# A change to a kernel

A Trainium2 kernel in raw Bass. Each change is traced through the code before it is run; then its result is given, and at the end why.

## The inputs

From the reference program:

~~~python
kernel_name = 'mk_adaln_ffn_d2_seqx_r8_3db213'
~~~

The reference program's inputs, by name, type and shape:

~~~text
x: float32 [128, 32, 256]
itok_B_0_7: int32 [128]
fside_8xS_0: float32 [8, 32]
itok_B_0_6: int32 [128]
L0_cond_weights: float32 [8, 32, 32]
L0_ffn_gate_w: float32 [8, 256]
L0_ffn_w1: float32 [8, 176, 256]
L0_ffn_w2: float32 [8, 256, 176]
L0_ffn_w3: float32 [8, 176, 256]
L0_ffn_sw1: float32 [352, 256]
L0_ffn_sw2: float32 [256, 352]
L0_ffn_sw3: float32 [352, 256]
L1_cond_W: float32 [256, 256]
L1_cond_A: float32 [8, 16, 256]
L1_cond_Bm: float32 [8, 256, 16]
L1_cond_scalings: float32 [8]
L1_ffn_w_gating: float32 [2, 256, 1024]
L1_ffn_w_linear: float32 [1024, 256]
~~~

## The kernel

This version passes the check below. Parts that the changes do not touch are left out, as marked.

~~~python
from contextlib import ExitStack
import numpy as np
import concourse.bass as bass
from concourse import mybir
F32 = mybir.dt.float32
F32R = mybir.dt.float32r
BF16 = mybir.dt.bfloat16
F16 = mybir.dt.float16
F8 = mybir.dt.float8e4
I32 = mybir.dt.int32
ALU = mybir.AluOpType
ACT = mybir.ActivationFunctionType
AX = mybir.AxisListType
P = 128
BATCH, CH, D = 128, 32, 256
TOK = BATCH * CH
TILES = TOK // P
GT = 4
GTOK = GT * P
GROUPS = TILES // GT
BPT = P // CH
E, INNER = 8, 176
SHARED = 2 * INNER
REST = INNER - P
LO_AT = 64
SC = 118
SCH = [(0, SC), (SC, SC), (2 * SC, SHARED - 2 * SC)]
KC = D // P
HID = 1024
HC = HID // P
SLOT_TILES = 2 * TILES + E
PAIRS = SLOT_TILES // 2
USED_TILES = 2 * TILES + E - 1
WORDS = SLOT_TILES // 8
W_STEPS = PAIRS // 2 - 2
WG_COLS = KC * 2 * HID // W_STEPS
WL_COLS = HC * D // W_STEPS
L1_PARTS = 4
WARM = 40
EARLY = GROUPS - 2
ENTRIES = 2 * TILES
FIRST_LANES = 36
POOL_WEIGHTS = 2
POOL_PLACES = 28
MASKED = -1e30
TROW = CH + 1
C_ID, C_LOW, C_BLK, _, C_ADAPTER, _, C_DESC, C_EXCL, C_J = 0, 128, 256, 260, 261, 262, 264, 272, 336
C_PACK = C_J + P
C_TOKEN = C_PACK + SLOT_TILES
C_COLS = C_TOKEN + TILES
MIDDLE = TOK // 2
FP8_MAX = 240.0
COND = ((0, 1), (2, 3))
LAST = ((0, 2, 6), (2, 3, 7), (3, 4, 5))
def tiles_of(i):
    return min(2, USED_TILES - 2 * i)
def adaln_ffn(nc, front_in, adapters, consts, table, x, gate, sw13, sw2, rw13, rw2, l1w, scal, wgate, wlin, out, kept, slots_out):
# ... lines 58 to 62 left out
    with ctx:
        base = [(nc.sbuf_base + 63) // 64 * 64]
        def at(name, shape, dt, place=None):
            place = base if place is None else place
            size = int(np.prod(shape[1:])) * mybir.dt.size(dt)
            t = nc.alloc_sbuf_tensor_at(name, shape, dt, offset=place[0])
            place[0] += (size + 63) // 64 * 64
            return t
        def sem(name):
            return ctx.enter_context(nc.semaphore(name))
        def psum(name, shape, dt=F32):
            return ctx.enter_context(nc.psum_tensor(name, shape, dt))
        cst = at("cst", [P, C_COLS], F32)
        xres = at("xres", [P, TILES, D], F32)
# ... lines 77 to 80 left out
        tword = at("tword", [1, WORDS], I32)
        early = [base[0]]
        tabr = at("tabr", [P, TROW, E], F32, early)
        hot = at("hot", [P, TILES, E], F32, early)
        wrow = at("wrow", [P, TILES, TROW], F32, early)
        prod = at("prod", [P, GT, TROW, E], F32, early)
        early[0] = base[0] + 4 * KC * SHARED * 4
        front = at("front", [P, TILES + E + BPT], I32, early)
        xtr_last = at("xtr_last", [P, GT, D], F32, early)
        bd = at("bd", [P, 2, GT, BPT, CH], F32, early)
        gatew = at("gatew", [P, KC, E], F32, early)
        scl = at("scl", [P, 1], F32, early)
        idi = at("idi", [P, BATCH], I32, early)
        w13h = at("w13h", [P, E, KC * SHARED], F32R)
        assert early[0] <= base[0], (early[0], base[0])
        w13l = at("w13l", [P, E, KC * SHARED], F32R)
        swst = at("swst", [P, KC * 2 * SHARED], F32, [base[0]])
        sw2st = at("sw2st", [P, 3 * D], F32, [base[0] + 8 * KC * SHARED])
# ... lines 99 to 114 left out
        sw13h = at("sw13h", [P, KC, 2 * SHARED], F32R, top)
        sw13l = at("sw13l", [P, KC, 2 * SHARED], F32R, top)
        sw2h = at("sw2h", [SC, 3, D], F32R, top)
# ... lines 118 to 146 left out
        def xtr_of(g):
            return xtr[:, g] if g < GROUPS - 1 else xtr_last[:, :, :]
        def xT_of(g):
            return xtT[:, g] if g < GROUPS - 1 else xtT_last[:, :, :]
        def x_hi_of(i):
            return xsh[:, i % 2 if i <= EARLY else 0]
        def x_lo_of(i):
            return xtL[:, i] if i < EARLY else xsh[:, 1] if i == EARLY else xtL_last[:, :, :]
        def hidden(name, place):
            return (at("sil" + name, [SC, 2, GTOK], F32, place), at("hsf" + name, [SC, 2, GTOK], F32, place),
                    at("hsh" + name, [SC, 3, GTOK], F32R, place), at("hsl" + name, [SC, 3, GTOK], F32R, place))
# ... lines 158 to 166 left out
        r1 = at("r1", [P, TILES, E], F32, pq)
# ... lines 168 to 172 left out
        s1 = at("s1", [P, TILES], F32, pq)
# ... lines 174 to 214 left out
        bank = [psum(f"bank{i}", [P, 512]) for i in range(8)]
        S = {}
        def s(name):
            if name not in S:
                S[name] = sem(name)
            return S[name]
        for name in ("ids_in front_in table_in const_in shapes_in gate_in sw_in hot_ready rows_ready c_link c_prep bd_ready "
                     "cond_done xt_ready T_done xtT_ready logit_psum "
                     "m_sub m_exp r_ob r_rank r_digits r_lanes r_places r_listed r_perm r_expert sw_hi sw_split "
                     "r_equal r_scaled xs_hi xs_split g_done u_done sil_ready h_ready hh_ready hs_split z_done z_added "
                     "rw_hi rw_split rw_split_pool "
# ... lines 226 to 230 left out
        x_first = [sem(f"x_first{h}") for h in range(2)]
        x_in = [sem(f"x_in{g}") for g in range(GROUPS)]
# ... lines 233 to 240 left out
        o_out = [sem(f"o_out{k}") for k in range(2)]
        ident = cst[:, C_ID:C_ID + P]
        def picks(t0, t1):
            shape = [P, t1 - t0, TROW, E]
            return (tabr[:, :, :].unsqueeze(1).broadcast_to(shape),
                    hot[:, t0:t1, :].unsqueeze(2).broadcast_to(shape))
        block = ctx.enter_context(nc.Block())
        @block.sync
        def _(sp):
            sp.dma_start(tabr[:, :, :].rearrange("p j e -> p (j e)"), table).then_inc(s("table_in"), 16)
            sp.dma_start(xres[:, 0:2, :], x_t[0][:, 0:2, :]).then_inc(x_first[0], 16)
            def load_x(g):
                sp.dma_start(xres[:, g * GT:(g + 1) * GT, :], x_t[g]).then_inc(x_in[g], 16)
            def load_expert(e):
                for raw, src in ((w13raw, rw13), (w2raw, rw2)):
                    sp.dma_start(raw[:, e, :], src[:, e, :]).then_inc(rw_in[e], 16)
            def keep(g):
                sp.wait_ge(s("xt_ready"), g * GT + GT)
                sp.dma_start(kept_t[g], xtr_of(g)).then_inc(kept_early if g < GROUPS - 2 else kept_late, 16)
# ... lines 260 to 265 left out
            load_x(5)
            sp.dma_start(sw2st[:, :], sw2).then_inc(s("sw_in"), 16)
            keep(2)
            load_x(6)
            keep(3)
            load_x(7)
            for g in range(4, GROUPS):
                keep(g)
                load_expert(g - 4)
            for e in range(4, E):
                sp.wait_ge(s("u_done"), e - 3)
                load_expert(e)
# ... lines 278 to 281 left out
            def load_step(p):
                if p >= 2:
                    sp.wait_ge(s("w_cast"), p - 1)
                for st, src, cols in ((wgst, wgate, WG_COLS), (wlst, wlin, WL_COLS)):
                    sp.dma_start(st[:, p * cols:(p + 1) * cols], src[:, p * cols:(p + 1) * cols]).then_inc(st_in[p % 2], 16)
# ... lines 287 to 304 left out
        def _(pool):
            pool.memset(onesb[:, :], 1.0).then_inc(s("c_prep"), 1)
            pool.memset(segm[:, :, :], 1.0).then_inc(s("c_prep"), 1)
            pool.wait_ge(s("c_prep"), 2)
            pool.memset(segm[:, :, 0:1], 0.0).then_inc(s("c_prep"), 1)
            for e in range(POOL_WEIGHTS):
                pool.wait_ge(s("rw_hi"), e + 1)
                for raw, hi, lo in ((w13raw, w13h, w13l), (w2raw, w2h, w2l)):
                    ins = pool.tensor_tensor(lo[:, e, :], raw[:, e, :], hi[:, e, :].bitcast(F32), ALU.subtract)
                ins.then_inc(s("rw_split_pool"), 1)
            pool.wait_ge(s("r_digits"), 1)
            for c in range(POOL_PLACES):
                t = c % TILES
# ... lines 318 to 332 left out
            def gather_tile(g, j):
                for k, buf in enumerate((ga, gb)):
                    pool.indirect_dma_start(out=buf[:, g % 2, j, :], out_offset=None, in_=slots_out,
                                            in_offset=bass.IndirectOffsetOnAxis(slot[:, k, g * GT + j:g * GT + j + 1], 0)
                                            ).then_inc(yg_in[g % 2] if g else first_in[j], 16)
            def gather(g):
                pool.wait_ge(s("comb_done"), (g - 1) * GT)
                for j in range(GT):
                    pool.wait_ge(s("gate_done"), (g - 2) * HC + 2 * j + 1)
                    gather_tile(g, j)
# ... lines 343 to 369 left out
        def _(act):
# ... lines 371 to 373 left out
            act.dma_start(gatew[:, :, :], gate).then_inc(s("gate_in"), 16)
            act.dma_start(cst[:, C_BLK:C_COLS], consts[:, C_BLK:C_COLS]).then_inc(s("const_in"), 16)
            act.dma_start(scl[:, :], scal).then_inc(s("gate_in"), 16)
            act.dma_start(idi[:, :], adapters.partition_broadcast(P)).then_inc(s("ids_in"), 16)
            def conditioned(i):
                for j in range(GT):
                    act.wait_ge(s("cond_done"), i * GT + j // 2 * 2 + 2)
                    act.activation(xtr_of(i)[:, j, :], bank[COND[i % 2][j // 2]][:, (j % 2) * D:(j % 2 + 1) * D], ACT.Identity,
                                   bias=wrow[:, i * GT + j, CH:CH + 1]).then_inc(s("xt_ready"), 1)
            def shared_x_hi(i):
                act.wait_ge(s("xtT_ready"), i * 2 + 2)
                if i >= 2:
                    act.wait_ge(s("u_done"), (i - 1 if i <= EARLY else i) * 3)
                act.activation(x_hi_of(i).rearrange("p a b -> p (a b)"), xT_of(i)[:, :, :].rearrange("p a b -> p (a b)"),
                               ACT.Copy).then_inc(s("xs_hi"), 1)
            def keep_xT(i):
                for h in range(2):
                    act.wait_ge(s("T_done"), i * 2 + h + 1)
                    act.activation(xT_of(i)[:, :, 2 * h * P:(2 * h + 2) * P].rearrange("p c (j q) -> p j c q", j=2),
                                   bank[6 + h][:, :].rearrange("p (j c q) -> p j c q", j=2, c=KC), ACT.Copy
                                   ).then_inc(s("xtT_ready"), 1)
            conditioned(0)
            keep_xT(0)
            conditioned(1)
            for g in range(2, 5):
                conditioned(g)
                keep_xT(g - 1)
            act.wait_ge(s("sw_in"), 32)
            for k in range(KC):
                act.activation(sw13h[:, k, :], swst[:, k * 2 * SHARED:(k + 1) * 2 * SHARED], ACT.Copy).then_inc(s("sw_hi"), 1)
                conditioned(5 + k)
                keep_xT(4 + k)
            act.activation(sw2h[:, :, :].rearrange("p a b -> p (a b)"), sw2st[0:SC, :], ACT.Copy).then_inc(s("sw_hi"), 1)
            shared_x_hi(0)
            conditioned(7)
            keep_xT(6)
            keep_xT(7)
            shared_x_hi(1)
            def shared_silu(i, c, buffers=hidden_s):
                sil, b, rows = buffers[0], c % 2, SCH[c][1]
                act.wait_ge(s("g_done"), i * 3 + c + 1)
                if c >= 2:
                    act.wait_ge(s("h_ready"), i * 3 + c - 1)
                act.activation(sil[0:rows, b, :], bank[b][0:rows, :], ACT.Silu).then_inc(s("sil_ready"), 1)
# ... lines 418 to 430 left out
            def routed_weight_hi(i):
                act.wait_ge(rw_in[i], 32)
                act.activation(w13h[:, i, :], w13raw[:, i, :], ACT.Copy)
                act.activation(w2h[:, i, :], w2raw[:, i, :], ACT.Copy).then_inc(s("rw_hi"), 1)
            act.wait_ge(s("sw_split"), KC + 1)
            act.wait_ge(s("xt_ready"), TILES)
            routed_weight_hi(0)
            act.wait_ge(kept_early, 16 * (GROUPS - 2))
            shared_silu(0, 0)
            routed_weight_hi(1)
# ... lines 441 to 467 left out
            def routed_x_hi(i, k):
                act.wait_ge(s("xr_T"), i + 1)
                n = tiles_of(i) * KC * P
                act.activation(xgh[:, k, 0:n], bank[3 - k][:, 0:n], ACT.Copy).then_inc(s("xr_hi"), 1)
            def routed_silu(i):
                for j in range(tiles_of(i)):
                    act.wait_ge(s("up_done"), 2 * i + j + 1)
                    act.activation(silr[:, j, :], bank[j][:, 0:INNER], ACT.Silu).then_inc(s("silr_ready"), 1)
# ... lines 476 to 491 left out
            def routed(i, k, first=False):
                routed_h_hi(i - 1)
                routed_x_hi(i + 1, k)
                routed_silu(i)
                routed_y(i - 1, k, first)
            def second_hi(q):
                act.wait_ge(s("l1_in"), 16)
                act.activation(l1h[:, q, :], l1st[:, q, :], ACT.Copy).then_inc(s("l1_hi"), 1)
# ... lines 500 to 517 left out
            def xa_hi(g):
                act.wait_ge(s("xa_m"), g + 1)
                act.activation(xah[:, :], xaf[:, :], ACT.Copy).then_inc(s("xa_hi"), 1)
# ... lines 521 to 559 left out
        def _(dve):
            links = [0]
            def link(ins):
                links[0] += 1
                ins.then_inc(s("c_link"), 1)
                dve.wait_ge(s("c_link"), links[0])
            dve.wait_ge(s("front_in"), 16)
            dve.tensor_tensor(hot[:, :, :], front[:, 0:TILES].unsqueeze(2).broadcast_to([P, TILES, E]),
                              front[:, TILES:TILES + E].bitcast(F32).unsqueeze(1).broadcast_to([P, TILES, E]), ALU.is_equal
                              ).then_inc(s("hot_ready"), 1)
            selected = [0]
            def select_rows(t0, t1):
                link(dve.tensor_tensor(prod[:, 0:t1 - t0], *picks(t0, t1), ALU.mult))
                dve.tensor_reduce(wrow[:, t0:t1, :].rearrange("p t j -> p (t j)"),
                                  prod[:, 0:t1 - t0].rearrange("p t j e -> p (t j) e"), AX.X, ALU.add
                                  ).then_inc(s("rows_ready"), 1)
                selected[0] += 1
                dve.wait_ge(s("rows_ready"), selected[0])
            def block_diagonal(t0, t1):
                i, n = t0 // GT, t1 - t0
                if i >= 2:
                    dve.wait_ge(s("cond_done"), (i - 1) * GT)
                dve.tensor_tensor(
                    bd[:, i % 2, t0 % GT:t0 % GT + n], wrow[:, t0:t1, 0:CH].unsqueeze(2).broadcast_to([P, n, BPT, CH]),
                    front[:, TILES + E:TILES + E + BPT].bitcast(F32).unsqueeze(1).unsqueeze(3).broadcast_to([P, n, BPT, CH]), ALU.mult
                    ).then_inc(s("bd_ready"), 1)
            def shared_x_lo(i):
                dve.wait_ge(s("xs_hi"), i + 1)
                if i == EARLY:
                    dve.wait_ge(s("u_done"), EARLY * 3)
                elif i <= 1:
                    dve.wait_ge(s("logit_psum"), i + 1)
                dve.tensor_tensor(x_lo_of(i).rearrange("p a b -> p (a b)"), xT_of(i)[:, :, :].rearrange("p a b -> p (a b)"),
                                  x_hi_of(i).bitcast(F32).rearrange("p a b -> p (a b)"), ALU.subtract).then_inc(s("xs_split"), 1)
            dve.wait_ge(s("table_in"), 16)
            dve.wait_ge(s("hot_ready"), 1)
            for h in range(2):
                select_rows(2 * h, 2 * h + 2)
                block_diagonal(2 * h, 2 * h + 2)
            for i in range(1, 3):
                select_rows(i * GT, (i + 1) * GT)
                block_diagonal(i * GT, (i + 1) * GT)
            def shared_weight_lo(k):
                dve.wait_ge(s("sw_hi"), k + 1)
                if k < KC:
                    dve.tensor_tensor(sw13l[:, k, :], swst[:, k * 2 * SHARED:(k + 1) * 2 * SHARED],
                                      sw13h[:, k, :].bitcast(F32), ALU.subtract).then_inc(s("sw_split"), 1)
                else:
                    dve.tensor_tensor(sw2l[:, :, :].rearrange("p a b -> p (a b)"), sw2st[0:SC, :],
                                      sw2h[:, :, :].bitcast(F32).rearrange("p a b -> p (a b)"), ALU.subtract
                                      ).then_inc(s("sw_split"), 1)
            for i in range(3, GROUPS):
                select_rows(i * GT, (i + 1) * GT)
                block_diagonal(i * GT, (i + 1) * GT)
            dve.wait_ge(s("shapes_in"), 16)
            dve.wait_ge(s("const_in"), 16)
            dve.tensor_scalar(lowb[:, :], cst[:, C_LOW:C_LOW + P], -1.0, None, ALU.add)
            dve.tensor_copy(seq[:, :], cst[:, C_J:C_J + P])
# ... lines 618 to 626 left out
            def shared_mul(i, chunks=range(3), buffers=hidden_s):
                for c in chunks:
                    hidden_mul(i, c, buffers)
                    hidden_lo(i, c, buffers)
            def hidden_mul(i, c, buffers=hidden_s):
                sil, hsf, _, _ = buffers
                rows, b = SCH[c][1], c % 2
                dve.wait_ge(s("sil_ready"), i * 3 + c + 1)
                dve.wait_ge(s("u_done"), i * 3 + c + 1)
                if i or c == 2:
                    dve.wait_ge(s("hs_split"), i * 3 + c // 2)
                dve.tensor_tensor(hsf[0:rows, b, :], sil[0:rows, b, :], bank[2 + b][0:rows, :],
                                  ALU.mult).then_inc(s("h_ready"), 1)
            def hidden_lo(i, c, buffers=hidden_s):
                _, hsf, hsh, hsl = buffers
                rows, b = SCH[c][1], c % 2
                dve.wait_ge(s("hh_ready"), i * 3 + c + 1)
                dve.tensor_tensor(hsl[0:rows, c, :], hsf[0:rows, b, :], hsh[0:rows, c, :].bitcast(F32),
                                  ALU.subtract).then_inc(s("hs_split"), 1)
            def add_shared(i, halves=range(2)):
                for h in halves:
                    dve.wait_ge(s("z_done"), i * 2 + h + 1)
                    rows = xres[:, bass.ds(i * GT + 2 * h, 2), :].rearrange("p a b -> p (a b)")
                    dve.tensor_tensor(rows, rows, bank[6 + h][:, :], ALU.add).then_inc(s("z_added"), 1)
            def routed_weight_lo(i):
                dve.wait_ge(s("rw_hi"), i + 1)
                for raw, hi, lo in ((w13raw, w13h, w13l), (w2raw, w2h, w2l)):
                    ins = dve.tensor_tensor(lo[:, i, :], raw[:, i, :], hi[:, i, :].bitcast(F32), ALU.subtract)
                ins.then_inc(s("rw_split"), 1)
            def over_e(v):
                return v.unsqueeze(2).broadcast_to([P, TILES, E])
            desc = cst[:, C_DESC:C_DESC + E].unsqueeze(1).broadcast_to([P, TILES, E])
            logit = bank[5][:, 0:TILES * E].rearrange("p (t e) -> p t e", t=TILES)
            hidden_mul(0, 0)
            dve.wait_ge(s("logit_psum"), GROUPS)
            link(dve.tensor_reduce(s1[:, :], logit, AX.X, ALU.max))
            dve.tensor_tensor(r1[:, :, :], logit, over_e(s1[:, :]), ALU.subtract).then_inc(s("m_sub"), 1)
            hidden_lo(0, 0)
            def nearest(hot):
                link(dve.tensor_reduce(s1[:, :], r3[:, :, :], AX.X, ALU.max))
                link(dve.tensor_tensor(hot, r3[:, :, :], over_e(s1[:, :]), ALU.is_equal))
# ... lines 668 to 711 left out
            def one_hot_lanes(c0, c1):
                dst = lanes_first[:, c0:c1, :] if c1 <= FIRST_LANES else lanes_rest[:, c0 - FIRST_LANES:c1 - FIRST_LANES, :]
                dve.tensor_tensor(dst, seq[:, :].unsqueeze(1).broadcast_to([P, c1 - c0, P]),
                                  lanef[:, c0:c1].unsqueeze(2).broadcast_to([P, c1 - c0, P]), ALU.is_equal
                                  ).then_inc(s("r_lanes"), c1 - c0)
            def one_hot_places(c0, c1):
                dve.tensor_tensor(places[:, c0:c1, :], seq[:, 0:SLOT_TILES].unsqueeze(1).broadcast_to([P, c1 - c0, SLOT_TILES]),
                                  placeh[:, c0:c1].unsqueeze(2).broadcast_to([P, c1 - c0, SLOT_TILES]), ALU.is_equal
                                  ).then_inc(s("r_equal"), c1 - c0)
            def probability(k, hot):
                link(dve.tensor_tensor(r1[:, :, :], r3[:, :, :], hot, ALU.mult))
                link(dve.tensor_reduce(prob[:, k, :], r1[:, :, :], AX.X, ALU.max))
# ... lines 724 to 776 left out
            add_shared(4, [0])
            hidden_lo(5, 0)
            add_shared(4, [1])
            routed_weight_lo(3)
            dve.wait_ge(s("r_listed"), 1)
            dve.tensor_scalar(perm[:, :], bank[5][:, 0:SLOT_TILES], float(MIDDLE), None, ALU.add).then_inc(s("r_perm"), 1)
            routed_weight_lo(4)
            hidden_mul(5, 1)
            routed_weight_lo(5)
            hidden_lo(5, 1)
# ... lines 787 to 790 left out
            def routed_x_lo(i, k):
                dve.wait_ge(s("xr_hi"), i + 1)
                n = tiles_of(i) * KC * P
                dve.tensor_tensor(xgl[:, k, 0:n], bank[3 - k][:, 0:n], xgh[:, k, 0:n].bitcast(F32),
                                  ALU.subtract).then_inc(s("xr_split"), 1)
# ... lines 796 to 826 left out
            def second_lo(q):
                dve.wait_ge(s("l1_hi"), q + 1)
                dve.tensor_tensor(l1l[:, q, :], l1st[:, q, :], l1h[:, q, :].bitcast(F32), ALU.subtract
                                  ).then_inc(s("l1_ready"), 1)
# ... lines 831 to 844 left out
            def combine_a(g, k, j):
                dve.scalar_tensor_tensor(ga[:, k, j, :], ga[:, k, j, :], prob[:, 0, bass.ds(g * GT + j, 1)],
                                         xres[:, bass.ds(g * GT + j, 1), :].rearrange("p a b -> p (a b)"),
                                         ALU.mult, ALU.add).then_inc(s("comb_a"), 1)
            def combine_b(g, k, j):
                dve.wait_ge(s("comb_a"), g * GT + j + 1)
                dve.scalar_tensor_tensor(xm[:, k, j, :], gb[:, k, j, :], prob[:, 1, bass.ds(g * GT + j, 1)],
                                         ga[:, k, j, :], ALU.mult, ALU.add).then_inc(s("comb_done"), 1)
            def gathered(g, k):
                dve.wait_ge(yg_in[k], g * 64 + 64 * k)
            def x_lo(g):
                for c in range(KC):
                    dve.wait_ge(s("xm_hi"), g * KC + c + 1)
                    dve.tensor_tensor(xml[:, c, :], bank[4 + c][:, :], xmh[:, c, :].bitcast(F32),
                                      ALU.subtract).then_inc(s("xm_split"), 1)
# ... lines 860 to 865 left out
            def xa_lo(g):
                dve.wait_ge(s("xa_hi"), g + 1)
                dve.tensor_tensor(xal[:, :], xaf[:, :], xah[:, :].bitcast(F32), ALU.subtract).then_inc(s("xa_split"), 1)
# ... lines 869 to 888 left out
            def to_act8(c):
                dve.tensor_scalar(act8[:, c, :], actb[:, c % 4, :], FP8_MAX, -FP8_MAX, ALU.min, ALU.max,
                                  saturate=False).then_inc(s("act8_ready"), 1)
            def first_a(j):
                dve.wait_ge(first_in[j], 32)
                combine_a(0, 0, j)
# ... lines 895 to 944 left out
        def _(pe):
            def three(dst, ah, al, bh, bl, first, last):
                pe.matmul(dst, al, bh, start=first, stop=False, skip_group_check=True)
                pe.matmul(dst, ah, bl, start=False, stop=False, skip_group_check=True)
                return pe.matmul(dst, ah, bh, start=False, stop=last, skip_group_check=True)
            def condition(i):
                if i >= 1:
                    pe.wait_ge(s("bd_ready"), i + 2)
                    pe.wait_ge(x_in[i], 16)
                if i >= 2:
                    pe.wait_ge(s("xt_ready"), i * GT - GT)
                for j in range(GT):
                    if i == 0 and j % 2 == 0:
                        pe.wait_ge(s("bd_ready"), j // 2 + 1)
                        pe.wait_ge(x_first[j // 2], 16)
                    pe.matmul(bank[COND[i % 2][j // 2]][:, (j % 2) * D:(j % 2 + 1) * D], bd[:, i % 2, j].rearrange("p a b -> p (a b)"),
                              xres[:, bass.ds(i * GT + j, 1), :].rearrange("p a b -> p (a b)"),
                              start=True, stop=True).then_inc(s("cond_done"), 1)
            def transpose_xt(i, first=False):
                for h in range(2):
                    pe.wait_ge(s("xt_ready"), i * GT + 2 * h + 2)
                    if not first:
                        pe.wait_ge(s("xtT_ready"), i * 2)
                    for j in range(2 * h, 2 * h + 2):
                        for c in range(KC):
                            col = ((j - 2 * h) * KC + c) * P
                            ins = pe.transpose(bank[6 + h][:, col:col + P], xtr_of(i)[:, j, c * P:(c + 1) * P], ident)
                    ins.then_inc(s("T_done"), 1)
            def router(i):
                pe.wait_ge(s("xtT_ready"), i * 2 + 2)
                for j in range(GT):
                    col = (i * GT + j) * E
                    for c in range(KC):
                        ins = pe.matmul(bank[5][:, col:col + E], xT_of(i)[:, c, j * P:(j + 1) * P], gatew[:, c, :],
                                        start=(c == 0), stop=(c == KC - 1), skip_group_check=True)
                ins.then_inc(s("logit_psum"), 1)
            pe.wait_ge(s("c_prep"), 1)
            for _ in range(WARM):
                pe.matmul(bank[3][:, 0:P], onesb[:, :], onesb[:, :], start=True, stop=True)
            condition(0)
            pe.wait_ge(s("shapes_in"), 16)
            transpose_xt(0, True)
            condition(1)
            pe.wait_ge(s("gate_in"), 32)
            router(0)
            condition(2)
            for i in range(1, GROUPS - 1):
                transpose_xt(i)
                if i >= 2:
                    router(i - 1)
                if i + 2 < GROUPS:
                    condition(i + 2)
            transpose_xt(GROUPS - 1)
            def ranks():
                pe.wait_ge(s("r_ob"), 1)
                pe.matmul(bank[4][:, 0:TILES * E], lowb[:, :], ohb[:, :, :].rearrange("p e t -> p (e t)"),
                          start=True, stop=False, skip_group_check=True)
                pe.wait_ge(s("c_prep"), 3)
                pe.matmul(bank[4][:, 0:TILES * E], onesb[:, :], upto[:, :, :].rearrange("p e t -> p (e t)"),
                          start=False, stop=False, skip_group_check=True)
                pe.matmul(bank[4][:, TILES * E:TILES * E + E], onesb[:, :], upto[:, :, TILES - 1:TILES].rearrange("p e t -> p (e t)"),
                          start=False, stop=True, skip_group_check=True).then_inc(s("r_rank"), 1)
# ... lines 1007 to 1018 left out
            def shared_up(i, first=False, parts=range(6)):
                if parts[0] == 0:
                    pe.wait_ge(s("xs_split"), i + 1)
                for part in parts:
                    c, factor = part // 2, part % 2
                    r0, rows = SCH[c]
                    if c >= 2 or not first:
                        pe.wait_ge(s("h_ready" if factor else "sil_ready"), i * 3 + (c - 1 if c >= 2 else 0))
                    col = factor * SHARED + r0
                    for k in range(KC):
                        ins = three(bank[2 * factor + c % 2][0:rows, :], sw13h[:, k, col:col + rows],
                                    sw13l[:, k, col:col + rows], x_hi_of(i)[:, k, :], x_lo_of(i)[:, k, :], k == 0, k == KC - 1)
                    ins.then_inc(s("u_done" if factor else "g_done"), 1)
            def shared_down(i, buffers=hidden_s, first=False, chunks=range(3)):
                _, _, hsh, hsl = buffers
                if not first and chunks[0] == 0:
                    pe.wait_ge(s("z_added"), i * 2)
                for c in chunks:
                    rows = SCH[c][1]
                    pe.wait_ge(s("hs_split"), i * 3 + c + 1)
                    for j in range(GT):
                        ins = three(bank[6 + j // 2][:, (j % 2) * D:(j % 2 + 1) * D],
                                    hsh[0:rows, c, j * P:(j + 1) * P], hsl[0:rows, c, j * P:(j + 1) * P],
                                    sw2h[0:rows, c, :], sw2l[0:rows, c, :], c == 0 and j % 2 == 0, c == 2)
                        if c == 2 and j % 2 == 1:
                            ins.then_inc(s("z_done"), 1)
            pe.wait_ge(s("sw_split"), KC + 1)
            shared_up(0, True, parts=[0])
            router(GROUPS - 2)
            shared_up(0, True, parts=[1])
            router(GROUPS - 1)
            shared_up(0, True, parts=range(2, 6))
            shared_down(0, first=True, chunks=range(2))
            shared_up(1, parts=range(2))
            shared_down(0, first=True, chunks=[2])
# ... lines 1054 to 1114 left out
            def experts_of(q):
                word = pe.value_load(tword[0:1, q:q + 1], min_val=0, max_val=E ** 8 - 1)
                one = [(word // E ** m) % E for m in range(8)]
                return [one[m:m + 2] for m in range(0, 8, 2)]
# ... lines 1119 to 1210 left out
                def product(c, j, b, at):
                    return pe.matmul(bank[b][:, at * D:(at + 1) * D], act8[:, c, j * P:(j + 1) * P], wl8[:, c, :],
                                     start=(c == 0 and at == 0), stop=(c == HC - 1), skip_group_check=True)
# ... lines 1214 to 1246 left out
def _constants():
    c = np.zeros((P, C_COLS), np.float32)
    p = np.arange(P)
    c[:, C_ID:C_ID + P] = np.eye(P)
    c[:, C_LOW:C_LOW + P] = p[:, None] < p[None, :]
    c[:, C_ADAPTER] = p // 16
    c[:, C_DESC:C_DESC + E] = E - np.arange(E)
    c[:, C_EXCL:C_EXCL + E * E] = (np.arange(E)[None, :] < np.arange(E)[:, None]).reshape(1, -1)
    c[:, C_J:C_PACK] = np.arange(P)
    c[:, C_TOKEN:] = np.arange(TILES)[None, :] * P + p[:, None] - MIDDLE
    c[:, C_PACK:C_TOKEN] = E ** (np.arange(SLOT_TILES) % 8)
    return c
def _by_partition(a, parts=P):
    k = a.shape[-2] // parts
    a = a.reshape(*a.shape[:-2], k, parts, a.shape[-1])
    return np.moveaxis(a, -2, 0)
def kernel(x, itok_B_0_7, fside_8xS_0, itok_B_0_6, L0_cond_weights, L0_ffn_gate_w, L0_ffn_w1, L0_ffn_w2, L0_ffn_w3,
# ... lines 1264 to 1269 left out
    for c, (r0, rows) in enumerate(SCH):
# ... lines 1271 to 1274 left out
    for at in (0, LO_AT):
        rw2[at:at + REST, :, 1] = L0_ffn_w2.transpose(2, 0, 1)[P:]
    l1w = np.stack([L1_cond_W.T[:P], L1_cond_W.T[P:],
                    np.concatenate([L1_cond_A.reshape(P, D).T[:P], L1_cond_A.reshape(P, D).T[P:]], 1),
                    L1_cond_Bm.transpose(0, 2, 1).reshape(P, D)], 1)
    shapes = np.zeros((P, E + BPT), f)
    shapes[:, 0:E] = np.arange(E)
    shapes[:, E:] = (np.arange(P) // CH)[:, None] == np.arange(BPT)[None]
    ins = {
        "front": np.concatenate([np.repeat(itok_B_0_7, CH).reshape(TILES, P).T, shapes.view(np.int32)], 1),
        "adapters": itok_B_0_6,
        "consts": _constants(),
        "table": np.tile(table.transpose(1, 2, 0).reshape(CH, TROW * E), (BPT, 1)),
# ... lines 1288 to 1300 left out
    for name, a in ins.items():
        a = np.ascontiguousarray(a)
        arrays[f"in_{name}"] = a
        args.append(nc.dram_tensor(f"in_{name}", a.shape, mybir.dt.from_np(a.dtype), kind="ExternalInput").ap())
    out = nc.dram_tensor("out_x", (TOK, D), F32, kind="ExternalOutput").ap()
    kept = nc.dram_tensor("kept", (TOK, D), F32).ap()
    slots_out = nc.dram_tensor("slots_out", (USED_TILES * P, D), F32).ap()
# ... lines 1308 to 1311 left out
~~~

## The check

Each version is built for the chip and then run in the instruction-level simulator with its race detector on. The run must end, and the outputs must be finite and agree with the reference within bounds. A version can fail by a data race, a semaphore race, a deadlock, NaN or inf, wrong values, a read of memory that it has not written, or a refusal by the build. The simulator fills memory that was never written with NaN and refuses most reads of bytes that still belong to an earlier tile. The race detector takes semaphore waits and drains, with what follows from them, as order. Queue order serves between TensorE's matmuls and transposes, except in the row-tile case below; on another engine it does not order a compute instruction's write after an earlier compute instruction's read, whatever the distance. It also counts as data races, when nothing orders them, two engines on one PSUM bank and 32-partition quadrant, reads included; two matmuls from different row tiles of one tiling mode into one bank and quadrant; and two Pool instructions in which different Q7 cores both read or both write the same 16 partitions, the cores being counted from each operand's start partition. A wait on an engine's compute instruction covers its earlier compute instructions. Most reads of SBUF or PSUM bytes last written under another tensor's name are refused, padding included.

## Change 1, to the kernel above

~~~diff
--- before.py
+++ after.py
@@ -23,6 +23,8 @@
 SHARED = 2 * INNER
 REST = INNER - P
 LO_AT = 64
+COLS = 32
+HALF = GROUPS // 2
 SC = 118
 SCH = [(0, SC), (SC, SC), (2 * SC, SHARED - 2 * SC)]
 KC = D // P
@@ -50,7 +52,6 @@
 C_COLS = C_TOKEN + TILES
 MIDDLE = TOK // 2
 FP8_MAX = 240.0
-COND = ((0, 1), (2, 3))
 LAST = ((0, 2, 6), (2, 3, 7), (3, 4, 5))
 def tiles_of(i):
     return min(2, USED_TILES - 2 * i)
@@ -81,14 +82,17 @@
         tword = at("tword", [1, WORDS], I32)
         early = [base[0]]
         tabr = at("tabr", [P, TROW, E], F32, early)
-        hot = at("hot", [P, TILES, E], F32, early)
-        wrow = at("wrow", [P, TILES, TROW], F32, early)
-        prod = at("prod", [P, GT, TROW, E], F32, early)
+        hot = at("hot", [P, 2 * TILES, E], F32, early)
+        wrow = at("wrow", [P, TILES, CH], F32, early)
+        prod = at("prod", [P, GT, CH, E], F32, early)
         early[0] = base[0] + 4 * KC * SHARED * 4
-        front = at("front", [P, TILES + E + BPT], I32, early)
+        front = at("front", [P, 2 * TILES + E], I32, early)
         xtr_last = at("xtr_last", [P, GT, D], F32, early)
-        bd = at("bd", [P, 2, GT, BPT, CH], F32, early)
+        bias_of = at("bias_of", [P, TILES, E], F32, early)
+        bias = at("bias", [P, TILES], F32, early)
         gatew = at("gatew", [P, KC, E], F32, early)
+        gate4 = at("gate4", [P, KC, HALF, COLS], F32, early)
+        lraw = at("lraw", [P, 2, P], F32, early)
         scl = at("scl", [P, 1], F32, early)
         idi = at("idi", [P, BATCH], I32, early)
         w13h = at("w13h", [P, E, KC * SHARED], F32R)
@@ -218,8 +222,8 @@
             if name not in S:
                 S[name] = sem(name)
             return S[name]
-        for name in ("ids_in front_in table_in const_in shapes_in gate_in sw_in hot_ready rows_ready c_link c_prep bd_ready "
-                     "cond_done xt_ready T_done xtT_ready logit_psum "
+        for name in ("ids_in front_in table_in const_in shapes_in gate_in sw_in hot_ready rows_ready c_link c_prep bias_made bias_ready "
+                     "cond_done xt_ready T_done xtT_ready gate_spread raw_done raw_kept logit_psum "
                      "m_sub m_exp r_ob r_rank r_digits r_lanes r_places r_listed r_perm r_expert sw_hi sw_split "
                      "r_equal r_scaled xs_hi xs_split g_done u_done sil_ready h_ready hh_ready hs_split z_done z_added "
                      "rw_hi rw_split rw_split_pool "
@@ -241,8 +245,8 @@
         o_out = [sem(f"o_out{k}") for k in range(2)]
         ident = cst[:, C_ID:C_ID + P]
         def picks(t0, t1):
-            shape = [P, t1 - t0, TROW, E]
-            return (tabr[:, :, :].unsqueeze(1).broadcast_to(shape),
+            shape = [P, t1 - t0, CH, E]
+            return (tabr[:, 0:CH, :].unsqueeze(1).broadcast_to(shape),
                     hot[:, t0:t1, :].unsqueeze(2).broadcast_to(shape))
         block = ctx.enter_context(nc.Block())
         @block.sync
@@ -269,9 +273,13 @@
             load_x(6)
             keep(3)
             load_x(7)
-            for g in range(4, GROUPS):
+            keep(4)
+            keep(5)
+            for g in range(6, GROUPS):
                 keep(g)
-                load_expert(g - 4)
+                load_expert(g - 6)
+            load_expert(2)
+            load_expert(3)
             for e in range(4, E):
                 sp.wait_ge(s("u_done"), e - 3)
                 load_expert(e)
@@ -307,6 +315,22 @@
             pool.memset(segm[:, :, :], 1.0).then_inc(s("c_prep"), 1)
             pool.wait_ge(s("c_prep"), 2)
             pool.memset(segm[:, :, 0:1], 0.0).then_inc(s("c_prep"), 1)
+            pool.wait_ge(s("hot_ready"), 1)
+            pool.wait_ge(s("table_in"), 16)
+            pool.tensor_tensor(bias_of[:, :, :], hot[:, TILES:, :], tabr[:, CH:TROW, :].broadcast_to([P, TILES, E]), ALU.mult
+                               ).then_inc(s("bias_made"), 1)
+            pool.memset(gate4[:, :, :, :], 0.0).then_inc(s("gate_spread"), 1)
+            pool.wait_ge(s("gate_in"), 32)
+            pool.wait_ge(s("gate_spread"), 1)
+            for m in range(HALF):
+                pool.tensor_copy(gate4[:, :, m, m * E:(m + 1) * E], gatew[:, :, :]).then_inc(s("gate_spread"), 1)
+            pool.wait_ge(s("sw_in"), 32)
+            for k in range(KC):
+                pool.tensor_copy(sw13h[:, k, :], swst[:, k * 2 * SHARED:(k + 1) * 2 * SHARED]).then_inc(s("sw_hi"), 1)
+            pool.wait_ge(s("xtT_ready"), 2)
+            pool.tensor_copy(x_hi_of(0).rearrange("p a b -> p (a b)"), xT_of(0)[:, :, :].rearrange("p a b -> p (a b)")
+                             ).then_inc(s("xs_hi"), 1)
+            pool.tensor_copy(sw2h[:, :, :].rearrange("p a b -> p (a b)"), sw2st[0:SC, :]).then_inc(s("sw_hi"), 1)
             for e in range(POOL_WEIGHTS):
                 pool.wait_ge(s("rw_hi"), e + 1)
                 for raw, hi, lo in ((w13raw, w13h, w13l), (w2raw, w2h, w2l)):
@@ -376,38 +400,33 @@
             act.dma_start(scl[:, :], scal).then_inc(s("gate_in"), 16)
             act.dma_start(idi[:, :], adapters.partition_broadcast(P)).then_inc(s("ids_in"), 16)
             def conditioned(i):
-                for j in range(GT):
-                    act.wait_ge(s("cond_done"), i * GT + j // 2 * 2 + 2)
-                    act.activation(xtr_of(i)[:, j, :], bank[COND[i % 2][j // 2]][:, (j % 2) * D:(j % 2 + 1) * D], ACT.Identity,
-                                   bias=wrow[:, i * GT + j, CH:CH + 1]).then_inc(s("xt_ready"), 1)
+                if i == 0:
+                    act.wait_ge(s("bias_ready"), 1)
+                for b in range(BPT):
+                    act.wait_ge(s("cond_done"), i * BPT + b + 1)
+                    act.activation(xtr_of(i)[:, b, :], bank[b][:, 0:D], ACT.Identity,
+                                   bias=bias[:, i * GT + b:i * GT + b + 1]).then_inc(s("xt_ready"), 1)
             def shared_x_hi(i):
                 act.wait_ge(s("xtT_ready"), i * 2 + 2)
+                act.wait_ge(s("xs_hi"), i)
                 if i >= 2:
                     act.wait_ge(s("u_done"), (i - 1 if i <= EARLY else i) * 3)
                 act.activation(x_hi_of(i).rearrange("p a b -> p (a b)"), xT_of(i)[:, :, :].rearrange("p a b -> p (a b)"),
                                ACT.Copy).then_inc(s("xs_hi"), 1)
             def keep_xT(i):
-                for h in range(2):
-                    act.wait_ge(s("T_done"), i * 2 + h + 1)
-                    act.activation(xT_of(i)[:, :, 2 * h * P:(2 * h + 2) * P].rearrange("p c (j q) -> p j c q", j=2),
-                                   bank[6 + h][:, :].rearrange("p (j c q) -> p j c q", j=2, c=KC), ACT.Copy
-                                   ).then_inc(s("xtT_ready"), 1)
+                for c in range(KC):
+                    act.wait_ge(s("T_done"), i * KC + c + 1)
+                    act.activation(xT_of(i)[:, c, :], bank[6 + c][:, :], ACT.Copy).then_inc(s("xtT_ready"), 1)
+            def keep_raw(h):
+                act.wait_ge(s("raw_done"), h + 1)
+                act.activation(lraw[:, h, :], bank[4][:, 0:P], ACT.Copy).then_inc(s("raw_kept"), 1)
             conditioned(0)
-            keep_xT(0)
-            conditioned(1)
-            for g in range(2, 5):
+            for g in range(1, GROUPS):
                 conditioned(g)
+                if g == HALF + 2:
+                    keep_raw(0)
                 keep_xT(g - 1)
-            act.wait_ge(s("sw_in"), 32)
-            for k in range(KC):
-                act.activation(sw13h[:, k, :], swst[:, k * 2 * SHARED:(k + 1) * 2 * SHARED], ACT.Copy).then_inc(s("sw_hi"), 1)
-                conditioned(5 + k)
-                keep_xT(4 + k)
-            act.activation(sw2h[:, :, :].rearrange("p a b -> p (a b)"), sw2st[0:SC, :], ACT.Copy).then_inc(s("sw_hi"), 1)
-            shared_x_hi(0)
-            conditioned(7)
-            keep_xT(6)
-            keep_xT(7)
+            keep_xT(GROUPS - 1)
             shared_x_hi(1)
             def shared_silu(i, c, buffers=hidden_s):
                 sil, b, rows = buffers[0], c % 2, SCH[c][1]
@@ -434,6 +453,7 @@
                 act.activation(w2h[:, i, :], w2raw[:, i, :], ACT.Copy).then_inc(s("rw_hi"), 1)
             act.wait_ge(s("sw_split"), KC + 1)
             act.wait_ge(s("xt_ready"), TILES)
+            keep_raw(1)
             routed_weight_hi(0)
             act.wait_ge(kept_early, 16 * (GROUPS - 2))
             shared_silu(0, 0)
@@ -564,8 +584,8 @@
                 ins.then_inc(s("c_link"), 1)
                 dve.wait_ge(s("c_link"), links[0])
             dve.wait_ge(s("front_in"), 16)
-            dve.tensor_tensor(hot[:, :, :], front[:, 0:TILES].unsqueeze(2).broadcast_to([P, TILES, E]),
-                              front[:, TILES:TILES + E].bitcast(F32).unsqueeze(1).broadcast_to([P, TILES, E]), ALU.is_equal
+            dve.tensor_tensor(hot[:, :, :], front[:, 0:2 * TILES].unsqueeze(2).broadcast_to([P, 2 * TILES, E]),
+                              front[:, 2 * TILES:].bitcast(F32).unsqueeze(1).broadcast_to([P, 2 * TILES, E]), ALU.is_equal
                               ).then_inc(s("hot_ready"), 1)
             selected = [0]
             def select_rows(t0, t1):
@@ -575,30 +595,20 @@
                                   ).then_inc(s("rows_ready"), 1)
                 selected[0] += 1
                 dve.wait_ge(s("rows_ready"), selected[0])
-            def block_diagonal(t0, t1):
-                i, n = t0 // GT, t1 - t0
-                if i >= 2:
-                    dve.wait_ge(s("cond_done"), (i - 1) * GT)
-                dve.tensor_tensor(
-                    bd[:, i % 2, t0 % GT:t0 % GT + n], wrow[:, t0:t1, 0:CH].unsqueeze(2).broadcast_to([P, n, BPT, CH]),
-                    front[:, TILES + E:TILES + E + BPT].bitcast(F32).unsqueeze(1).unsqueeze(3).broadcast_to([P, n, BPT, CH]), ALU.mult
-                    ).then_inc(s("bd_ready"), 1)
             def shared_x_lo(i):
                 dve.wait_ge(s("xs_hi"), i + 1)
                 if i == EARLY:
                     dve.wait_ge(s("u_done"), EARLY * 3)
                 elif i <= 1:
-                    dve.wait_ge(s("logit_psum"), i + 1)
+                    dve.wait_ge(s("raw_done"), 1)
                 dve.tensor_tensor(x_lo_of(i).rearrange("p a b -> p (a b)"), xT_of(i)[:, :, :].rearrange("p a b -> p (a b)"),
                                   x_hi_of(i).bitcast(F32).rearrange("p a b -> p (a b)"), ALU.subtract).then_inc(s("xs_split"), 1)
             dve.wait_ge(s("table_in"), 16)
             dve.wait_ge(s("hot_ready"), 1)
-            for h in range(2):
-                select_rows(2 * h, 2 * h + 2)
-                block_diagonal(2 * h, 2 * h + 2)
-            for i in range(1, 3):
-                select_rows(i * GT, (i + 1) * GT)
-                block_diagonal(i * GT, (i + 1) * GT)
+            select_rows(0, GT)
+            dve.wait_ge(s("bias_made"), 1)
+            dve.tensor_reduce(bias[:, :], bias_of[:, :, :], AX.X, ALU.add).then_inc(s("bias_ready"), 1)
+            select_rows(GT, 2 * GT)
             def shared_weight_lo(k):
                 dve.wait_ge(s("sw_hi"), k + 1)
                 if k < KC:
@@ -608,9 +618,8 @@
                     dve.tensor_tensor(sw2l[:, :, :].rearrange("p a b -> p (a b)"), sw2st[0:SC, :],
                                       sw2h[:, :, :].bitcast(F32).rearrange("p a b -> p (a b)"), ALU.subtract
                                       ).then_inc(s("sw_split"), 1)
-            for i in range(3, GROUPS):
+            for i in range(2, GROUPS):
                 select_rows(i * GT, (i + 1) * GT)
-                block_diagonal(i * GT, (i + 1) * GT)
             dve.wait_ge(s("shapes_in"), 16)
             dve.wait_ge(s("const_in"), 16)
             dve.tensor_scalar(lowb[:, :], cst[:, C_LOW:C_LOW + P], -1.0, None, ALU.add)
@@ -656,11 +665,18 @@
             def over_e(v):
                 return v.unsqueeze(2).broadcast_to([P, TILES, E])
             desc = cst[:, C_DESC:C_DESC + E].unsqueeze(1).broadcast_to([P, TILES, E])
-            logit = bank[5][:, 0:TILES * E].rearrange("p (t e) -> p t e", t=TILES)
+            def logit(h):
+                return bank[5][:, h * P:(h + 1) * P].rearrange("p (j m e) -> p m j e", j=GT, m=HALF)
+            def half(v, h):
+                return v[:, h * TILES // 2:(h + 1) * TILES // 2]
             hidden_mul(0, 0)
-            dve.wait_ge(s("logit_psum"), GROUPS)
-            link(dve.tensor_reduce(s1[:, :], logit, AX.X, ALU.max))
-            dve.tensor_tensor(r1[:, :, :], logit, over_e(s1[:, :]), ALU.subtract).then_inc(s("m_sub"), 1)
+            dve.wait_ge(s("logit_psum"), 2)
+            for h in range(2):
+                link(dve.tensor_reduce(half(s1, h).rearrange("p (m j) -> p m j", m=HALF), logit(h), AX.X, ALU.max))
+                ins = dve.tensor_tensor(half(r1, h).rearrange("p (m j) e -> p m j e", m=HALF), logit(h),
+                                        half(s1, h).rearrange("p (m j) -> p m j", m=HALF).unsqueeze(3).broadcast_to([P, HALF, GT, E]),
+                                        ALU.subtract)
+            ins.then_inc(s("m_sub"), 1)
             hidden_lo(0, 0)
             def nearest(hot):
                 link(dve.tensor_reduce(s1[:, :], r3[:, :, :], AX.X, ALU.max))
@@ -777,9 +793,9 @@
             add_shared(4, [0])
             hidden_lo(5, 0)
             add_shared(4, [1])
-            routed_weight_lo(3)
             dve.wait_ge(s("r_listed"), 1)
             dve.tensor_scalar(perm[:, :], bank[5][:, 0:SLOT_TILES], float(MIDDLE), None, ALU.add).then_inc(s("r_perm"), 1)
+            routed_weight_lo(3)
             routed_weight_lo(4)
             hidden_mul(5, 1)
             routed_weight_lo(5)
@@ -948,53 +964,56 @@
                 pe.matmul(dst, ah, bl, start=False, stop=False, skip_group_check=True)
                 return pe.matmul(dst, ah, bh, start=False, stop=last, skip_group_check=True)
             def condition(i):
+                pe.wait_ge(s("rows_ready"), i + 1)
+                for sem_in in x_first if i == 0 else [x_in[i]]:
+                    pe.wait_ge(sem_in, 16)
+                for b in range(BPT):
+                    if i >= 1:
+                        pe.wait_ge(s("xt_ready"), (i - 1) * BPT + b + 1)
+                    rows = slice(b * CH, (b + 1) * CH)
+                    for j in range(GT):
+                        ins = pe.matmul(bank[b][j * CH:(j + 1) * CH, 0:D], wrow[rows, i * GT + j, :], xres[rows, i * GT + j, :],
+                                        start=True, stop=True, tile_position=(b * CH, j * CH))
+                    ins.then_inc(s("cond_done"), 1)
+            def transpose_xt(i):
                 if i >= 1:
-                    pe.wait_ge(s("bd_ready"), i + 2)
-                    pe.wait_ge(x_in[i], 16)
-                if i >= 2:
-                    pe.wait_ge(s("xt_ready"), i * GT - GT)
-                for j in range(GT):
-                    if i == 0 and j % 2 == 0:
-                        pe.wait_ge(s("bd_ready"), j // 2 + 1)
-                        pe.wait_ge(x_first[j // 2], 16)
-                    pe.matmul(bank[COND[i % 2][j // 2]][:, (j % 2) * D:(j % 2 + 1) * D], bd[:, i % 2, j].rearrange("p a b -> p (a b)"),
-                              xres[:, bass.ds(i * GT + j, 1), :].rearrange("p a b -> p (a b)"),
-                              start=True, stop=True).then_inc(s("cond_done"), 1)
-            def transpose_xt(i, first=False):
-                for h in range(2):
-                    pe.wait_ge(s("xt_ready"), i * GT + 2 * h + 2)
-                    if not first:
-                        pe.wait_ge(s("xtT_ready"), i * 2)
-                    for j in range(2 * h, 2 * h + 2):
-                        for c in range(KC):
-                            col = ((j - 2 * h) * KC + c) * P
-                            ins = pe.transpose(bank[6 + h][:, col:col + P], xtr_of(i)[:, j, c * P:(c + 1) * P], ident)
-                    ins.then_inc(s("T_done"), 1)
+                    pe.wait_ge(s("xtT_ready"), i * 2)
+                for b in range(BPT):
+                    pe.wait_ge(s("xt_ready"), i * BPT + b + 1)
+                    for c in range(KC):
+                        ins = pe.transpose(bank[6 + c][:, :].rearrange("p (j b r) -> p b j r", j=GT, b=BPT)[:, b],
+                                           xtr_of(i)[:, b, c * P:(c + 1) * P], ident)
+                        if b == BPT - 1:
+                            ins.then_inc(s("T_done"), 1)
             def router(i):
+                h, m = i // HALF, i % HALF
                 pe.wait_ge(s("xtT_ready"), i * 2 + 2)
-                for j in range(GT):
-                    col = (i * GT + j) * E
-                    for c in range(KC):
-                        ins = pe.matmul(bank[5][:, col:col + E], xT_of(i)[:, c, j * P:(j + 1) * P], gatew[:, c, :],
-                                        start=(c == 0), stop=(c == KC - 1), skip_group_check=True)
-                ins.then_inc(s("logit_psum"), 1)
+                if m == 0 and h:
+                    pe.wait_ge(s("raw_kept"), h)
+                for c in range(KC):
+                    for j in range(GT):
+                        ins = pe.matmul(bank[4][j * COLS:(j + 1) * COLS, 0:P], gate4[:, c, m, :],
+                                        xT_of(i)[:, c, j * P:(j + 1) * P], start=(m == 0 and c == 0),
+                                        stop=(m == HALF - 1 and c == KC - 1), tile_position=(0, j * COLS), skip_group_check=True)
+                if m == HALF - 1:
+                    ins.then_inc(s("raw_done"), 1)
+            def logits(h):
+                pe.wait_ge(s("raw_kept"), h + 1)
+                pe.transpose(bank[5][:, h * P:(h + 1) * P], lraw[:, h, :], ident).then_inc(s("logit_psum"), 1)
             pe.wait_ge(s("c_prep"), 1)
             for _ in range(WARM):
                 pe.matmul(bank[3][:, 0:P], onesb[:, :], onesb[:, :], start=True, stop=True)
             condition(0)
             pe.wait_ge(s("shapes_in"), 16)
-            transpose_xt(0, True)
-            condition(1)
-            pe.wait_ge(s("gate_in"), 32)
-            router(0)
-            condition(2)
-            for i in range(1, GROUPS - 1):
+            for i in range(GROUPS - 1):
+                condition(i + 1)
                 transpose_xt(i)
-                if i >= 2:
+                if i == 1:
+                    pe.wait_ge(s("gate_spread"), 1 + HALF)
+                if i >= 1:
                     router(i - 1)
-                if i + 2 < GROUPS:
-                    condition(i + 2)
-            transpose_xt(GROUPS - 1)
+                if i == HALF + 1:
+                    logits(0)
             def ranks():
                 pe.wait_ge(s("r_ob"), 1)
                 pe.matmul(bank[4][:, 0:TILES * E], lowb[:, :], ohb[:, :, :].rearrange("p e t -> p (e t)"),
@@ -1044,10 +1063,13 @@
                             ins.then_inc(s("z_done"), 1)
             pe.wait_ge(s("sw_split"), KC + 1)
             shared_up(0, True, parts=[0])
+            transpose_xt(GROUPS - 1)
             router(GROUPS - 2)
             shared_up(0, True, parts=[1])
             router(GROUPS - 1)
-            shared_up(0, True, parts=range(2, 6))
+            shared_up(0, True, parts=[2])
+            logits(1)
+            shared_up(0, True, parts=range(3, 6))
             shared_down(0, first=True, chunks=range(2))
             shared_up(1, parts=range(2))
             shared_down(0, first=True, chunks=[2])
@@ -1253,7 +1275,8 @@
     c[:, C_DESC:C_DESC + E] = E - np.arange(E)
     c[:, C_EXCL:C_EXCL + E * E] = (np.arange(E)[None, :] < np.arange(E)[:, None]).reshape(1, -1)
     c[:, C_J:C_PACK] = np.arange(P)
-    c[:, C_TOKEN:] = np.arange(TILES)[None, :] * P + p[:, None] - MIDDLE
+    rows = np.arange(TOK).reshape(GROUPS, BPT, GT, CH).transpose(0, 2, 1, 3)
+    c[:, C_TOKEN:] = rows.reshape(TILES, P).T - MIDDLE
     c[:, C_PACK:C_TOKEN] = E ** (np.arange(SLOT_TILES) % 8)
     return c
 def _by_partition(a, parts=P):
@@ -1277,11 +1300,11 @@
     l1w = np.stack([L1_cond_W.T[:P], L1_cond_W.T[P:],
                     np.concatenate([L1_cond_A.reshape(P, D).T[:P], L1_cond_A.reshape(P, D).T[P:]], 1),
                     L1_cond_Bm.transpose(0, 2, 1).reshape(P, D)], 1)
-    shapes = np.zeros((P, E + BPT), f)
-    shapes[:, 0:E] = np.arange(E)
-    shapes[:, E:] = (np.arange(P) // CH)[:, None] == np.arange(BPT)[None]
+    subjects = itok_B_0_7.reshape(GROUPS, GT, BPT)
+    shapes = np.tile(np.arange(E, dtype=f), (P, 1))
     ins = {
-        "front": np.concatenate([np.repeat(itok_B_0_7, CH).reshape(TILES, P).T, shapes.view(np.int32)], 1),
+        "front": np.concatenate([np.repeat(itok_B_0_7, CH).reshape(TILES, P).T,
+                                 np.repeat(subjects.transpose(0, 2, 1), CH).reshape(TILES, P).T, shapes.view(np.int32)], 1),
         "adapters": itok_B_0_6,
         "consts": _constants(),
         "table": np.tile(table.transpose(1, 2, 0).reshape(CH, TROW * E), (BPT, 1)),
~~~

### Trace

1. Hunks in order.
   - Constants: COLS=32 and HALF=4 are added; COND is removed.
   - Early SBUF: `hot` doubles; `wrow` and `prod` lose the bias column; `front` widens; `bd` goes; `bias_of`, `bias`, `gate4` and `lraw` come.
   - Semaphores: `bd_ready` goes; `bias_made`, `bias_ready`, `gate_spread`, `raw_done` and `raw_kept` come.
   - `picks` uses CH rows.
   - SP: expert loads 0 to 2 move later.
   - Pool: makes `bias_of`, `gate4`, `sw13h`, `x_hi_of(0)` and `sw2h`.
   - ACT: `conditioned` reads banks 0-3, `keep_xT` goes per chunk, `keep_raw` reads bank 4.
   - DVE: block diagonals go, `bias` reduce comes, `shared_x_lo` waits on `raw_done`, logits are viewed by half, `routed_weight_lo(3)` moves.
   - PE: tiled `condition`, strided transposes, router in bank 4, `logits` into bank 5, and `transpose_xt(7)` moved after `shared_up(0, parts=[0])`.
   - Host: C_TOKEN and `front`.

2. Space in the early area. `tabr` takes 1056→1088 bytes, `hot` 2048, `wrow` 4096, `prod` 4096: 11328 in all. The next place starts at 4*2*352*4 = 11264. So `prod` covers the first 64 bytes of `front`. Is `front` read afterwards? Its only printed reader is the `hot` comparison. DVE then has `dve.wait_ge(s("hot_ready"), 1)` before `select_rows(0, GT)` writes `prod`. Each later `prod` read follows a full write under that name. The overlap is harmless on the printed lines. From 11264 on: 320+4096+1024+128+64+1024+1024+64+512 = 8256, which ends at 19520, under the 22528 of `w13h`. The assert holds.

3. Overwrites by `w13h`. Expert 0 covers `tabr` and part of `hot`. ACT waits `xt_ready` 32 first, which follows every condition matmul, and `bias_ready` followed Pool's `bias_made`. `gate4` and `lraw` lie in expert 6, whose cast comes long after `logits(1)`. `scl` and `idi` move from expert 7 to expert 6; their readers are left out.

4. Conditioning values. For tile (i,j), block b, K=32 rows `b*CH` and M=32 give output partitions `j*CH` of bank b. Among the condition matmuls bank b belongs to row tile b alone, so no two of their row tiles meet in one bank. The bias index uses subjects transposed to (g,b,j), repeated by channel: partition j*32+r, column g*4+b, as needed. The positions match the start partitions, as the Trainium skill's TensorE page requires.

5. Transposes and token order. Input partitions (j,r) of block b go to columns j*128+b*32+r, so xT is in plain token order. `kept` holds token (g,j,b,r) at g*512+b*128+j*32+r if its left-out view is by tile and partition. C_TOKEN gives rows[g,j,b,r] = exactly that number. Each transpose overwrites its own columns. `T_done` rises at b=3 for each c, and `keep_xT` waits i*2+c+1. That agrees.

6. Router. Output partition j*32+m*8+e accumulates over eight matmuls, with zero columns for the other m. `start` is true only for m=0, c=0, and the four column tiles are separate quadrants, so no `start` clears another group. Group h=1 waits `raw_kept` 1. Transposed columns (j,m,e) match the view `p m j e`, and tile h*16+m*4+j matches `half`. `gate_spread` reaches 1+4, as PE waits. These values hold.

7. Semaphores with two writers. `xs_hi` gets its first increment from Pool and its second from ACT, which has `act.wait_ge(s("xs_hi"), i)` with i=1. Ordered. `sw_hi` is now Pool's alone.

8. Deadlock walk. PE i=4 runs `router(3)`, giving `raw_done` 1. ACT at g=6 needs `cond_done` 28 (PE i=5, before its router) and then keeps raw. `router(4)` and `logits(0)` follow. ACT `keep_xT(7)` needs T7, which needs `sw_split` 3 and `xs_split` 1. Those come from Pool copies and DVE. The DVE calls at lines 618 to 626 are left out; if `shared_x_lo(1)` stood before the last weight split there would be a cycle, but that is not shown. `keep_raw(1)` follows `router(7)`, and `logits(1)` follows it. No cycle on printed lines.

9. `x_lo(0)` and `x_lo(1)` waited for the routers of groups 0 and 1; `raw_done` 1 covers routers 0 to 3. Later groups follow `logit_psum` 2, which covers router 7. Closed.

10. Reuse of bank 0 at the end of conditioning. PE writes bank 0 in `condition(7)`, and ACT reads it in `conditioned(7)`, b=0, raising `xt_ready` to 29. The next writer is `shared_up(0, True, parts=[0])`: bank[2*0+0], rows 0:118, all 512 columns. With `first` true and c=0 it waits only `xs_split` 1, after `sw_split` 3. Before the change, `transpose_xt(GROUPS - 1)` stood ahead and waited `xt_ready` 32. Now it stands after.

11. Does another wait give PE that order? `condition(7)` waits at most `xt_ready` 28. `transpose_xt(6)` waits `xt_ready` up to 28 and `xtT_ready` 12. `router(5)` waits `xtT_ready` 12, which is `keep_xT(5)`. On ACT the order is conditioned(6), keep_raw(0), keep_xT(5), conditioned(7), so 12 is reached before the read of bank 0.

12. By way of `sw_split` and `xs_split`: DVE waits `sw_hi` from Pool, `xs_hi` 1 from Pool and `raw_done` 1 from PE. Pool waits `sw_in` 32 and `xtT_ready` 2. None follows `conditioned(7)`. In the old code ACT made these copies, the first `x_hi` after `conditioned(6)`, and the transposes gave the rest. `select_rows` lost its `cond_done` waits as well, and those never reached 29 anyway. Only an unseen DVE wait could supply the order.

13. Consequence: ACT reading bank 0, quadrants 0-3, is unordered with a PE write to the same bank and quadrants. The Trainium skill's PSUM page names that pairing a collision, and a late ACT would also read overwritten values. Parts 1 onward follow T7, which waits `xt_ready` 32, so banks 1 to 3 are covered.

14. Weighing. Layout, accumulation and counts agree. The one open ordering is bank 0 between `conditioned(7)` and the first shared-up part, and the printed waits stop at 28 where 29 is needed. The forecast is a data race on PSUM bank 0, with some doubt left for the omitted DVE lines.

Verdict before the run: it fails with a data race (chance of passing: 24 in 100).

### Result

The version failed with a data race.

~~~text
PsumBankConflict: PSUM bank conflict (core 0): PE WRITE(bank0) and the earlier Activation READ(bank0) both use PSUM bank 0, partitions 0-31, and nothing orders them: the earlier instruction is Activation instruction #49 and engine PE is only synchronized with Activation instructions through #48.
Prior Instruction I-1018 : ACT Activation wait:S[cond_done]>=29 out=[dt.float32@xtr_last_61_set:[[1024, 128], [1, 256]]] in=[dt.float32@bank0_set:[[512, 128], [1, 256]], dt.float32@bias_63_set+28:[[32, 128], [1, 1]], 1, 0] func=ActivationFunctionType.Identity  update:S[xt_ready]++1
Current Instruction I-3922 :  PE Matmult wait:S[xs_split]>=1 out=[dt.float32@bank0_set:[[512, 118], [1, 512]]] in=[dt.float32r@xsh_102_set:[[2048, 128], [1, 512]], dt.float32r@sw13l_82_set:[[1408, 128], [1, 118]]] start_tensor_calc=True stop_tensor_calc=False tile_size=(128, 128) tile_position=(0, 0) 
~~~

## Trying a fix

Step 10 found it: `Activation instruction #49`, which waits `cond_done` 29 and raises `xt_ready` to 29, reads `bank0`. The PE `Matmult` of `shared_up(0, True, parts=[0])` waits only `xs_split` 1 and knows ACT through #48. Before it, PE needs `xt_ready` 29.

~~~diff
--- before.py
+++ after.py
@@ -1063,4 +1063,5 @@
                             ins.then_inc(s("z_done"), 1)
             pe.wait_ge(s("sw_split"), KC + 1)
+            pe.wait_ge(s("xt_ready"), (GROUPS - 1) * BPT + 1)
             shared_up(0, True, parts=[0])
             transpose_xt(GROUPS - 1)
~~~

The wait is for 7*4+1 = 29, the increment of the ACT read of bank 0. PE has already issued `condition(7)`, so ACT reaches that count without part 0 and no cycle arises. Banks 1 to 3 are first written after `transpose_xt(GROUPS - 1)`, which waits 32. No count changes. The remaining risk is a later fault that the stop hid, in left-out lines or in the placement of the expert loads. Chance of passing: 82 in 100.

The patched version passed the check.

The pass confirms that the added wait orders the bank 0 pair, that `xt_ready` 29 is reached, and that the printed check finds no hidden fault; the patched version was not run on a chip. The patch cures the fault and keeps `transpose_xt(GROUPS - 1)` behind part 0. It gives up only part 0's freedom to start before that ACT read. No other hunk is proven alone, and no further place needs mending on the printed lines.

## Why change 1 failed

The deciding rule comes from the check and the Trainium skill's PSUM page: two engines on one bank and quadrant must be ordered, reads included. Before the change, `transpose_xt(GROUPS - 1)` stood ahead of `shared_up` and waited `xt_ready` 32, which covered every conditioned read.

On a chip. The program would be harmed (not run) when ACT lags: the skill gives `PSUM_COLLISION` and wrong read data, and a later read would fetch shared-up sums.

The trace in hindsight. The forecast before the run was right. Steps 10 to 12 decided it: the needed count lies one above the printed `xt_ready` waits.

Step 12 is false in "`select_rows` lost its `cond_done` waits": the removed waits stood in `block_diagonal`, with (i-1)*GT at most 24 at i=7.

Doubts in steps 8 and 12 rested on left-out DVE lines 618 to 626. The message settles that no unseen wait orders the pair, and the patched version, which runs through, settles that there is no cycle. Step 5 left the layout of `kept` open, and step 9 took later `shared_x_lo` calls to follow `logit_psum` 2; the pass of the patched version contradicts neither.

To carry over. When a block is moved behind a PSUM write, or copies move to another engine, list the waits the block carried and recount the highest semaphore value the writer still holds against the last access, read or write, of that bank and quadrant by another engine.
